# A change to a kernel

A Trainium2 kernel in raw Bass. Each change is traced through the code before it is run; then its result is given, and at the end why.

## The inputs

From the reference program:

~~~python
kernel_name = 'mk_xattn_ffn_d2_seqx_r8_d4d31c'
~~~

The reference program's inputs, by name, type and shape:

~~~text
x: float32 [16, 128, 128]
ctx_1024: float32 [16, 128, 128]
L0_xattn_Wq: float32 [128, 8]
L0_xattn_bq: float32 [8]
L0_xattn_Wout: float32 [128, 128]
L0_xattn_bout: float32 [128]
L0_ffn_fc1_A: float32 [32, 128, 64]
L0_ffn_fc1_B: float32 [32, 64, 512]
L0_ffn_fc2_A: float32 [32, 512, 64]
L0_ffn_fc2_B: float32 [32, 64, 128]
L0_ffn_fc1_logits: float32 [32]
L0_ffn_fc2_logits: float32 [32]
L1_xattn_Wq: float32 [128, 128]
L1_xattn_bq: float32 [128]
L1_xattn_Wk: float32 [128, 128]
L1_xattn_bk: float32 [128]
L1_xattn_Wv: float32 [128, 128]
L1_xattn_bv: float32 [128]
L1_xattn_Wo: float32 [128, 128]
L1_xattn_bo: float32 [128]
L1_ffn_w_r1: float32 [128, 32]
L1_ffn_b_r1: float32 [32]
L1_ffn_w_r2: float32 [32, 8]
L1_ffn_b_r2: float32 [8]
L1_ffn_w_h1: float32 [128, 32]
L1_ffn_b_h1: float32 [32]
L1_ffn_w_h2: float32 [32, 1]
L1_ffn_b_h2: float32 [1]
L1_ffn_expert_w1: float32 [8, 256, 64]
L1_ffn_expert_b1: float32 [8, 64]
L1_ffn_expert_w2: float32 [8, 64, 384]
L1_ffn_expert_b2: float32 [8, 384]
L1_ffn_w_s1: float32 [256, 64]
L1_ffn_b_s1: float32 [64]
L1_ffn_w_s2: float32 [64, 384]
L1_ffn_b_s2: float32 [384]
L1_ffn_shared_weight: float32 []
L1_ffn_w_f1: float32 [128, 256]
L1_ffn_b_f1: float32 [256]
L1_ffn_w_f2: float32 [256, 128]
L1_ffn_b_f2: float32 [128]
L1_ffn_integration_weight: float32 [128]
L1_ffn_mu: float32 [128]
~~~

## The kernel

This version passes the check below. Parts that the changes do not touch are left out, as marked.

~~~python
import numpy as np
import concourse.bass as bass
from concourse import mybir
from contextlib import ExitStack
B, S, D = 16, 128, 128
T = B * S
CH = 512
NCH = T // CH
BPC = CH // S
DH, HEADS = 8, 16
NF = S // 2 + 1
TOPK = int(2 * np.log(256))
PRIM, RANK, FF = 32, 64, 512
KC = PRIM * RANK // 128
FT = FF // 128
E, H, HT = 8, 64, 4
ITER = 2
EPS = 1e-5
NEG = -3.0e38
PACK_A = [("wv", 128, D), ("wq8", 128, DH), ("bq8", 128, DH), ("log1", 128, PRIM), ("log2", 128, PRIM),
          ("wout", 128, D), ("cl", 128, NF), ("sl", 128, NF), ("cf", NF, S), ("sf", NF, S),
          ("a1", NF, 1), ("a2", NF, 1), ("bout", 128, 1), ("ident", 128, 128),
          ("bk", 128, 1), ("wk", 128, D)]
VK = D + DH
VB = CH // VK
VG = -(-B // VB)
PACK_B = [("wq", 128, D), ("wo", 128, D), ("bq", 128, 1), ("bv", 128, 1), ("bo", 128, 1),
# ... lines 28 to 33 left out
def columns(layout):
    at, out = 0, {}
    for name, rows, cols in layout:
        out[name] = (rows, at, cols)
        at += cols
    return out, at
def build(nc, d_xtok, d_xT, d_ctxT, d_packA, d_packB, d_a1, d_b1, d_a2, d_b2, d_out):
    F, BF, U32 = mybir.dt.float32, mybir.dt.bfloat16, mybir.dt.uint32
    ALU, ACT, AX = mybir.AluOpType, mybir.ActivationFunctionType, mybir.AxisListType
    colA, nA = columns(PACK_A)
    colB, nB = columns(PACK_B)
    SCALE = 1.0 / float(np.sqrt(np.float32(D)))
    ctx = ExitStack()
    with ctx:
        def sb(name, shape, dt=F):
            return ctx.enter_context(nc.sbuf_tensor(name, shape, dt))
        sems = {}
        def sem(name):
            if name not in sems:
                sems[name] = ctx.enter_context(nc.semaphore(name))
            return sems[name]
# ... lines 55 to 60 left out
        a1_f = sb("a1", [128, KC * D])
        b1_f = sb("b1", [128, KC * FF])
        a2_f = sb("a2", [128, KC * FF])
        b2_f = sb("b2", [128, KC * D])
# ... lines 65 to 67 left out
        b2 = b2_f[:, :].rearrange("p (k d) -> p k d", k=KC)
        def A(name, a=0, b=None):
            r, at, n = colA[name]
            return pA[0:r, at + a:at + (n if b is None else b)]
        def W(name, a=0, b=None):
            r, at, n = colB[name]
            return pB[0:r, at + a:at + (n if b is None else b)]
        bank = [ctx.enter_context(nc.psum_tensor(f"bank{i}", [128, 512], F)) for i in range(8)]
# ... lines 76 to 114 left out
        bqs = sb("bqs", [128, 1])
# ... lines 116 to 122 left out
        xi = sb("xi", [128, T])
# ... lines 124 to 130 left out
        cf2 = sb("cf2", [128, 2, B])
        idxb = b1_f[:, 0:2 * T].rearrange("p (c a n) -> p c a n", c=NCH, a=2)
        m72 = sb("m72", [96, 2, T], BF)
        cb = hB_f[:, :].rearrange("p (c a n) -> p c a n", c=NCH, a=2)
        onesb = sb("onesb", [96, CH], BF)
        bparts = sb("bparts", [96, 2, 3 * D], BF)
        bhi = a1_f[0:96, 0:9 * D].bitcast(BF).rearrange("p (q i n) -> p q i n", q=3, i=2)
        brem = b2_f[0:96, 0:12 * D].rearrange("p (q i n) -> p q i n", q=2, i=2)
        iwh = sb("iwh", [128, 1])
        bh2h = sb("bh2h", [128, 1])
        vT = a1_f
        hid = a2_f[:, 0:HT * CH].rearrange("p (f n) -> p f n", f=HT)
        hs = kT[0:H, 3 * CH:4 * CH]
        hm = a2_f[:, HT * CH:3 * HT * CH].rearrange("p (a f n) -> p a f n", a=2, f=HT)
        ew = a2_f[:, 3 * HT * CH:4 * HT * CH].rearrange("p (f n) -> p f n", f=4)
# ... lines 146 to 152 left out
        th = zz[:, 2 * CH:3 * CH]
        h1 = zz[0:32, 3 * CH:4 * CH]
        rr = ctxT[:, 3 * CH:4 * CH]
        res = xT
        def ck(c):
            return slice(c * CH, (c + 1) * CH)
        ident = A("ident")
        block = ctx.enter_context(nc.Block())
        def vk_bank(g):
            return bank[2 + g % 2][:, 0:VB * VK].rearrange("p (b n) -> p b n", b=VB)
        STEPS = ITER * NCH
        SLOTS = NCH + 2
        LN = {}
        for t in range(-1, SLOTS):
            for which, c in (("att", t - 1), ("ffn", t + 1), ("rt", t - 2)):
                if 0 <= c < NCH:
# ... lines 169 to 171 left out
        def _(sp):
# ... lines 173 to 179 left out
            for f in range(FT):
                cols = slice(f * 128, (f + 1) * 128)
                sp.dma_start(a2[:, :, cols], d_a2[:, :, cols]).then_inc(sem(f"in_a2_{f}"), 16)
            sp.dma_start(pB[:, :], d_packB).then_inc(sem("in_B"), 16)
            for c in range(NCH):
                sp.wait_ge(sem("res"), c + 1)
                sp.dma_start(d_out[:, ck(c)], res[:, ck(c)]).then_inc(sem("out"), 16)
            sp.wait_ge(sem("out"), 16 * NCH)
        @block.gpsimd
        def _(pool):
# ... lines 190 to 202 left out
            for s in range(STEPS):
# ... lines 204 to 210 left out
                if s >= NCH:
                    pool.wait_ge(sem("v1"), c + 1)
                    if s > NCH:
                        pool.wait_ge(sem("u"), 3 * (s - NCH))
# ... lines 215 to 218 left out
        def _(act):
# ... lines 220 to 236 left out
            act.wait_ge(sem("negmax"), 1)
            act.activation(ecor[:, 0, :], cor[:, 0, :], ACT.Exp, bias=red[:, 6:7]).then_inc(sem("ecor"), 1)
            act.wait_ge(sem("w1_ps"), 1)
            act.activation(w1[:, :], bank[6][:, :], ACT.Copy).then_inc(sem("w1"), 1)
            act.wait_ge(sem("y_ps"), 1)
            act.activation(yb[:, :], bank[4][:, 0:128], ACT.Identity, bias=A("bout")).then_inc(sem("yb"), 1)
            def ln_evac(which, c, dst):
                act.wait_ge(sem("zt_ps"), LN[which, c] + 1)
                act.activation(dst, bank[6][:, :], ACT.Copy).then_inc(sem("z"), 1)
            def z_ffn(c):
                if c >= 2:
                    act.wait_ge(sem("fh_ps"), FT * (c - 1))
                ln_evac("ffn", c, zT[:, c % 2, :])
            def z_att(c):
                if c >= 1:
                    act.wait_ge(sem("q_ps"), c)
                ln_evac("att", c, z3[:, :])
            def gelus(c, tiles):
                for f in tiles:
                    act.wait_ge(sem("fh_ps"), FT * c + f + 1)
                    if c >= 2:
                        act.wait_ge(sem("fo_ps"), c - 1)
                    act.activation(hB[:, c % 2, f, :], bank[2 + f % 2][:, :], ACT.Gelu_apprx_tanh)\
                        .then_inc(sem("fh"), 1)
            def q_evac(c):
                act.wait_ge(sem("q_ps"), c + 1)
                if c >= 2:
                    act.wait_ge(sem("s_ps"), c - 1)
                act.activation(qT[:, c % 2, :], bank[5][:, :], ACT.Identity, bias=bqs[:, 0:1], scale=SCALE)\
                    .then_inc(sem("q"), 1)
            def exps(c):
                act.wait_ge(sem("nmax"), c + 1)
                if c >= 2:
                    act.wait_ge(sem("pn"), c - 1)
                for j in range(BPC):
                    act.activation(prob[:, c % 2, j, :], bank[7][:, j * S:(j + 1) * S], ACT.Exp,
                                   bias=nmax[:, c % 2, j:j + 1], accum_out=psum_[:, c % 2, j:j + 1])\
                        .then_inc(sem("prob"), 1)
            def o_evac(c):
                act.wait_ge(sem("o_ps"), c + 1)
                if c >= 2:
                    act.wait_ge(sem("x3_ps"), c - 1)
                act.activation(oT[:, c % 2, :], bank[7][:, :], ACT.Identity, bias=W("bv"))\
                    .then_inc(sem("o"), 1)
            def r1_gelu(c):
                act.wait_ge(sem("r1_ps"), c + 1)
                if c >= 2:
                    act.wait_ge(sem("lg_ps"), c - 1)
                act.activation(r1[0:32, c % 2, :], bank[4][0:32, :], ACT.Gelu, bias=W("br1"))\
                    .then_inc(sem("r1"), 1)
            def second_exp(c):
                act.wait_ge(sem("dl"), c + 1)
                t = slice(c * BPC, (c + 1) * BPC)
                act.activation(rt[:, 1, t], rt[:, 0, t], ACT.Exp).then_inc(sem("de"), 1)
            def expand_evac(c, ba, bb):
                for k in range(2):
                    act.wait_ge(sem("idx_ps"), 2 * c + k + 1)
                    act.activation(idxb[:, c, k, :], bank[(ba, bb)[k]][:, :], ACT.Copy)\
                        .then_inc(sem("idx"), 1)
            z_ffn(0)
            gelus(0, (0, 1))
            act.wait_ge(sem("w2_ps"), 1)
            act.activation(w2[:, :, :], bank[7][:, :].rearrange("p (a d) -> p a d", a=FT), ACT.Copy)\
                .then_inc(sem("w2"), 1)
            gelus(0, (2, 3))
            act.wait_ge(sem("bqs"), 1)
            act.activation(swc[:, 0:1], W("sw"), ACT.Exp, scale=-1.0).then_inc(sem("swe"), 1)
            for t in range(SLOTS):
                f, a, q, x = (0 <= t - i < NCH for i in range(4))
                if x and not f:
                    second_exp(t - 3)
                    expand_evac(t - 3, 2, 3)
                if f and t:
                    gelus(t, (0, 1))
                if q:
# ... lines 312 to 321 left out
                    z_ffn(t + 1)
                if a:
                    exps(t - 1)
                if x and f:
                    second_exp(t - 3)
                    expand_evac(t - 3, 2, 3)
                if q:
                    ln_evac("rt", t - 2, xi[:, ck(t - 2)])
                    r1_gelu(t - 2)
            second_exp(NCH - 1)
            def refine1(s):
                for j in range(2):
                    act.wait_ge(sem("f1_ps"), 2 * s + j + 1)
                    if s >= 1:
                        act.wait_ge(sem("f2_ps"), s)
                    act.activation(fh[:, j, :], bank[6 + (j + 1) % 2][:, :], ACT.Gelu,
                                   bias=W("bf1", j, j + 1)).then_inc(sem("fhg"), 1)
                act.wait_ge(sem("h1_ps"), s + 1)
                if s >= 1:
                    act.wait_ge(sem("h2_ps"), s)
                act.activation(h1, bank[7][0:32, :], ACT.Gelu, bias=W("bh1")).then_inc(sem("h1"), 1)
            def refine2(s):
                act.wait_ge(sem("h2_ps"), s + 1)
                if s >= 1:
                    act.wait_ge(sem("rr"), 2 * s)
                act.activation(th, bank[7][:, :], ACT.Tanh, bias=bh2h[:, 0:1], scale=0.5)\
                    .then_inc(sem("th"), 1)
            for s in range(STEPS + 1):
                it2 = s >= NCH
                if s < STEPS:
                    for j in range(HT):
                        act.wait_ge(sem("hid_ps"), 5 * s + j + 1)
                        if s >= 1:
                            act.wait_ge(sem("hm"), 8 * (s - 1) + 2 * j + 2)
                        act.activation(hid[:, j, :], bank[6 + j % 2][:, :], ACT.Gelu,
                                       bias=W("eb1", j, j + 1)).then_inc(sem("hid"), 1)
                    act.wait_ge(sem("hid_ps"), 5 * s + 5)
                    if s >= 1:
                        act.wait_ge(sem("g_ps"), 3 * (s - 1) + 1)
                    act.activation(hs, bank[6][0:H, :], ACT.Gelu, bias=W("bs1")).then_inc(sem("hs"), 1)
                if s == 0:
                    expand_evac(NCH - 1, 0, 1)
                else:
                    refine1(s - 1)
                    refine2(s - 1)
# ... lines 367 to 375 left out
                act.wait_ge(sem("ex"), s + 1)
                act.activation(ab[:, :, :], ab[:, :, :], ACT.Ln, bias=1.0).then_inc(sem("ln"), 1)
                for k in range(3):
                    r = 0
                    if it2:
# ... lines 381 to 384 left out
                        act.activation(ta[:, k, :], bank[(2 * k) % 3][:, :], ACT.Tanh, scale=0.5)\
                            .then_inc(sem("ta"), 1)
                    act.wait_ge(sem("g_ps"), 3 * s + k + 1)
                    if s >= 1:
                        act.wait_ge(sem("xn"), s)
# ... lines 390 to 392 left out
        def _(dve):
            chain = [0]
            def link(ins):
                chain[0] += 1
                ins.then_inc(sem("dve_chain"), 1)
                dve.wait_ge(sem("dve_chain"), chain[0])
# ... lines 399 to 493 left out
            for c in range(NCH):
                xv = xT[:, ck(c)].rearrange("p (b h c) -> p b h c", b=BPC, h=HEADS)
                yv = yb[:, c * BPC * DH:(c + 1) * BPC * DH].rearrange("p (b c) -> p b c", b=BPC)\
                    .unsqueeze(2).to_broadcast([128, BPC, HEADS, DH])
                dve.tensor_tensor(xv, xv, yv, ALU.add).then_inc(sem("x1"), 1)
            def ln_stats(which, c):
                n = LN[which, c]
                t = bank[n % 2]
                dve.wait_ge(sem("tok_ps"), n + 1)
                for j in range(BPC):
                    dve.bn_stats(lst[:, n % 2, j, :], t[:, j * D:(j + 1) * D]).then_inc(sem("lst"), 1)
                for j in range(BPC):
                    dve.wait_ge(sem("lst"), BPC * n + j + 1)
                    dve.bn_aggr(lmv[:, n % 2, j, :], lst[:, n % 2, j, :]).then_inc(sem("lmv"), 1)
                dve.wait_ge(sem("lmv"), BPC * (n + 1))
                dve.tensor_scalar(lve[:, n % 2, :], lmv[:, n % 2, :, 1], EPS, None, ALU.add)\
                    .then_inc(sem("lve"), 1)
            def ln_scale(which, c):
                n = LN[which, c]
                t = bank[n % 2]
                dve.wait_ge(sem("lrs"), n + 1)
                if n >= 2:
                    dve.wait_ge(sem("zt_ps"), n - 1)
                for j in range(BPC):
                    dve.tensor_scalar(ztok[:, n % 2, j, :], t[:, j * D:(j + 1) * D], lmv[:, n % 2, j, 0:1],
                                      lrs[:, n % 2, j:j + 1], ALU.subtract, ALU.mult)\
                        .then_inc(sem("ztok"), 1)
            def ffn_add(c):
                dve.wait_ge(sem("fo_ps"), c + 1)
                dve.tensor_tensor(xT[:, ck(c)], bank[4][:, :], xT[:, ck(c)], ALU.add)\
                    .then_inc(sem("x2"), 1)
            def att_max(c):
                dve.wait_ge(sem("s_ps"), c + 1)
                dve.tensor_reduce(nmax[:, c % 2, :], bank[7][:, :].rearrange("p (b k) -> p b k", b=BPC),
                                  AX.X, ALU.max, negate=True).then_inc(sem("nmax"), 1)
            def att_norm(c):
                dve.wait_ge(sem("prob"), BPC * (c + 1))
                link(dve.reciprocal(prec[:, c % 2, :], psum_[:, c % 2, :]))
                if c >= 2:
                    dve.wait_ge(sem("pt_ps"), c - 1)
                dve.tensor_tensor(pn[:, c % 2], prob[:, c % 2],
                                  prec[:, c % 2, :].unsqueeze(2).to_broadcast([128, BPC, S]), ALU.mult)\
                    .then_inc(sem("pn"), 1)
            def att_pt(c):
                dve.wait_ge(sem("pt_ps"), c + 1)
                if c >= 2:
                    dve.wait_ge(sem("o_ps"), c - 1)
                dve.tensor_copy(pT[:, c % 2], bank[5][:, :].rearrange("p (b k) -> p b k", b=BPC))\
                    .then_inc(sem("pT"), 1)
            def att_add(c):
                dve.wait_ge(sem("x3_ps"), c + 1)
                dve.scalar_tensor_tensor(xT[:, ck(c)], bank[5][:, :], W("bo"), xT[:, ck(c)],
                                         ALU.add, ALU.add).then_inc(sem("x3"), 1)
            def route(c):
                t = slice(c * BPC, (c + 1) * BPC)
                dve.wait_ge(sem("lg_ps"), c + 1)
                dve.tensor_copy(lg[:, t, :], bank[4][:, 0:BPC * E].rearrange("p (b e) -> p b e", b=BPC))\
                    .then_inc(sem("lg"), 1)
                dve.wait_ge(sem("lg"), c + 1)
                for b in range(c * BPC, (c + 1) * BPC):
                    dve.max(top[:, b, :], lg[:, b, :]).then_inc(sem("top"), 1)
                for b in range(c * BPC, (c + 1) * BPC):
                    dve.wait_ge(sem("top"), b + 1)
                    dve.max_index(tix[:, b, :], top[:, b, :], lg[:, b, :]).then_inc(sem("tix"), 1)
                dve.tensor_tensor(rt[:, 0, t], top[:, t, 1], top[:, t, 0], ALU.subtract).then_inc(sem("dl"), 1)
                dve.wait_ge(sem("tix"), (c + 1) * BPC)
                dve.tensor_copy(tif[:, t, :], tix[:, t, :]).then_inc(sem("tif"), 1)
            def weigh(c):
                t = slice(c * BPC, (c + 1) * BPC)
                dve.wait_ge(sem("de"), c + 1)
                link(dve.tensor_scalar(rt[:, 2, t], rt[:, 1, t], 1.0, None, ALU.add))
                link(dve.reciprocal(rt[:, 3, t], rt[:, 2, t]))
                link(dve.tensor_tensor(rt[:, 4, t], rt[:, 1, t], rt[:, 3, t], ALU.mult))
                for k in range(2):
                    dve.tensor_scalar(cf2[:, k, t], rt[:, 3 + k, t], swc[:, 3:4], None, ALU.mult)\
                        .then_inc(sem("cf2"), 1)
            def expand_evac(c, ba, bb):
                for k in range(2):
                    dve.wait_ge(sem("idx"), 2 * c + k + 1)
                    dve.tensor_scalar(m72[:, k, ck(c)], idxb[0:96, c, k, :], W("bias_expert"), None,
                                      ALU.is_equal).then_inc(sem("m72"), 1)
                for k in range(2):
                    dve.wait_ge(sem("c_ps"), 2 * c + k + 1)
                    dve.tensor_copy(cb[:, c, k, :], bank[(ba, bb)[k]][:, :]).then_inc(sem("cb"), 1)
            ln_stats("ffn", 0)
            ln_scale("ffn", 0)
            def consts():
                dve.wait_ge(sem("in_B"), 16)
                dve.tensor_scalar(bqs[:, :], W("bq"), SCALE, None, ALU.mult).then_inc(sem("bqs"), 1)
                dve.tensor_scalar(iwh[:, :], W("iw"), 0.5, None, ALU.mult).then_inc(sem("consts"), 1)
                dve.tensor_scalar(bh2h[:, :], W("bh2"), 0.5, None, ALU.mult).then_inc(sem("consts"), 1)
                dve.wait_ge(sem("swe"), 1)
                link(dve.tensor_scalar(swc[:, 1:2], swc[:, 0:1], 1.0, None, ALU.add))
                link(dve.reciprocal(swc[:, 2:3], swc[:, 1:2]))
                link(dve.tensor_scalar(swc[:, 3:4], swc[:, 2:3], -1.0, 1.0, ALU.mult, ALU.add))
            def bias_parts():
                for i, n in enumerate(("eb2", "bs2")):
                    link(dve.tensor_copy(bhi[:, 0, i, :], W(n)))
                    link(dve.tensor_tensor(brem[:, 0, i, :], W(n), bhi[:, 0, i, :], ALU.subtract))
                    link(dve.tensor_copy(bhi[:, 1, i, :], brem[:, 0, i, :]))
                    link(dve.tensor_tensor(brem[:, 1, i, :], brem[:, 0, i, :], bhi[:, 1, i, :], ALU.subtract))
                    link(dve.tensor_copy(bhi[:, 2, i, :], brem[:, 1, i, :]))
                    for q in range(3):
                        p = slice(32 * q, 32 * q + 32)
                        dve.tensor_copy(bparts[p, i, :], bhi[p, q, i, :]).then_inc(sem("bparts"), 1)
            for t in range(SLOTS):
                f, a, q, x = (0 <= t - i < NCH for i in range(4))
                if q:
                    att_pt(t - 2)
# ... lines 603 to 605 left out
                if t + 1 < NCH:
                    ln_stats("ffn", t + 1)
                    ln_scale("ffn", t + 1)
                if t == 0:
                    consts()
                if x and not f:
                    weigh(t - 3)
                    expand_evac(t - 3, 2, 3)
                if q:
                    att_add(t - 2)
                    ln_stats("rt", t - 2)
# ... lines 617 to 620 left out
                if a:
                    att_norm(t - 1)
                if x and f:
                    weigh(t - 3)
                    expand_evac(t - 3, 2, 3)
                if f:
                    ffn_add(t)
                if t == 1:
                    bias_parts()
                if q:
                    route(t - 2)
            weigh(NCH - 1)
            dve.wait_ge(sem("consts"), 2)
            def refine(s):
                c = s % NCH
                dve.wait_ge(sem("f2_ps"), s + 1)
                dve.tensor_scalar(rr, bank[6][:, :], W("bf2"), iwh[:, 0:1], ALU.add, ALU.mult)\
                    .then_inc(sem("rr"), 1)
                dve.wait_ge(sem("rr"), 2 * s + 1)
                dve.wait_ge(sem("th"), s + 1)
                dve.scalar_tensor_tensor(rr, th, 1.0, rr, ALU.add, ALU.mult)\
                    .then_inc(sem("rr"), 1)
                dve.wait_ge(sem("rr"), 2 * s + 2)
                dve.tensor_tensor(xi[:, ck(c)], xi[:, ck(c)], rr, ALU.add).then_inc(sem("xi"), 1)
                if s >= NCH:
                    dve.wait_ge(sem("xi"), s + 1)
                    dve.tensor_tensor(res[:, ck(c)], xi[:, ck(c)], xT[:, ck(c)], ALU.add)\
                        .then_inc(sem("res"), 1)
            for s in range(STEPS):
                c = s % NCH
                it2 = s >= NCH
                if s == 0:
                    dve.wait_ge(sem("z"), 3 * NCH)
                    expand_evac(NCH - 1, 0, 1)
                if s >= 1:
                    dve.wait_ge(sem("ew"), 2 * s)
                dve.tensor_scalar(ew[:, 0, :], xi[:, ck(c)], W("mu"), None, ALU.subtract).then_inc(sem("e0"), 1)
                if it2:
                    dve.tensor_scalar(pw[:, 0, :], vT[:, ck(c)], swc[:, 2:3], None, ALU.mult)\
                        .then_inc(sem("pw0"), 1)
                dve.wait_ge(sem("e0"), s + 1)
                dve.tensor_scalar(ew[:, 1, :], ew[:, 0, :], swc[:, 2:3], None, ALU.mult).then_inc(sem("e1"), 1)
                if s < NCH:
                    dve.wait_ge(sem("idx"), 2 * (c + 1))
                for j in range(HT):
                    dve.wait_ge(sem("hid"), HT * s + j + 1)
                    if s >= 1 and j == 0:
                        dve.wait_ge(sem("g_ps"), 3 * s)
                    for k in range(2):
                        dve.scalar_tensor_tensor(hm[:, k, j, :], idxb[:, c, k, :], W("tile_expert", j, j + 1),
                                                 hid[:, j, :], ALU.is_equal, ALU.mult)\
                            .then_inc(sem("hm"), 1)
                if s >= 1:
                    refine(s - 1)
                dve.wait_ge(sem("ln"), s + 1)
# ... lines 676 to 700 left out
                else:
# ... lines 702 to 707 left out
                    dve.scalar_tensor_tensor(vT[:, ck(c)], sm[:, 0, :], -1.0, sm[:, 2, :],
                                             ALU.mult, ALU.subtract).then_inc(sem("v1"), 1)
                dve.wait_ge(sem("y"), 3 * s + 3)
                link(dve.tensor_tensor(tg[:, 0, :], tg[:, 0, :], tg[:, 1, :], ALU.add))
# ... lines 712 to 718 left out
        def _(pe):
            def mm(out, lhsT, rhs, start=True, stop=True):
                return pe.matmul(out, lhsT, rhs, start=start, stop=stop)
# ... lines 722 to 736 left out
            for c in range(NCH):
                if c >= 2:
                    pe.wait_ge(sem("k"), c - 1)
                mm(bank[6 + c % 2][:, :], A("wk"), ctxT[:, ck(c)]).then_inc(sem("k_ps"), 1)
            pe.wait_ge(sem("in_x"), 16)
            for b in range(B):
# ... lines 743 to 749 left out
            mm(bank[5][0:NF, 0:128], reB[:, 0, :], A("cf"), stop=False)
            mm(bank[5][0:NF, 0:128], reB[:, 1, :], A("sf"), start=False).then_inc(sem("cor_ps"), 1)
            pe.wait_ge(sem("a1s"), 1)
            pe.wait_ge(sem("k"), NCH)
# ... lines 754 to 760 left out
            mm(bank[4][:, 0:128], cw[:, 0, :], ab_f[:, 2, :], stop=False)
            mm(bank[4][:, 0:128], cw[:, 1, :], ab_f[:, 3, :], start=False).then_inc(sem("y_ps"), 1)
            def compose_w2(f):
                pe.wait_ge(sem(f"in_a2_{f}"), 16)
                for k in range(KC):
                    last = mm(bank[7][:, f * D:(f + 1) * D], a2[:, k, f * 128:(f + 1) * 128], b2[:, k, :],
                              start=k == 0, stop=k == KC - 1)
                if f == FT - 1:
                    last.then_inc(sem("w2_ps"), 1)
            def ln_tok(which, c, ready):
                n = LN[which, c]
                pe.wait_ge(sem(ready), c + 1)
                if n >= 2:
                    pe.wait_ge(sem("ztok"), BPC * (n - 1))
                for j in range(BPC):
                    t = c * BPC + j
                    last = pe.transpose(bank[n % 2][:, j * 128:(j + 1) * 128], xT[:, t * 128:(t + 1) * 128],
                                        ident)
                last.then_inc(sem("tok_ps"), 1)
            def ln_zt(which, c):
                n = LN[which, c]
                pe.wait_ge(sem("ztok"), BPC * (n + 1))
                if n == 0:
                    pe.wait_ge(sem("w1"), 1)
                else:
                    pe.wait_ge(sem("z"), n)
                for j in range(BPC):
                    last = pe.transpose(bank[6][:, j * 128:(j + 1) * 128], ztok[:, n % 2, j, :], ident)
                last.then_inc(sem("zt_ps"), 1)
            def ffn_up(c, tiles):
                pe.wait_ge(sem("z"), LN["ffn", c] + 1)
                for f in tiles:
                    n = FT * c + f
                    if n >= 2:
                        pe.wait_ge(sem("fh"), n - 1)
                    mm(bank[2 + f % 2][:, :], w1[:, f * 128:(f + 1) * 128], zT[:, c % 2, :])\
                        .then_inc(sem("fh_ps"), 1)
            def ffn_down(c):
                if c >= 1:
                    pe.wait_ge(sem("x2"), c)
                if c >= 3:
                    pe.wait_ge(sem("lg"), c - 2)
                for f in range(FT):
                    pe.wait_ge(sem("fh"), FT * c + f + 1)
                    last = mm(bank[4][:, :], w2[:, f, :], hB[:, c % 2, f, :],
                              start=f == 0, stop=f == FT - 1)
                last.then_inc(sem("fo_ps"), 1)
            def q_proj(c):
                pe.wait_ge(sem("z"), LN["att", c] + 1)
                if c >= 1:
                    pe.wait_ge(sem("x3"), c)
                mm(bank[5][:, :], W("wq"), z3[:, :]).then_inc(sem("q_ps"), 1)
            def scores(c):
                pe.wait_ge(sem("q"), c + 1)
                if c >= 1:
                    pe.wait_ge(sem("o"), c)
                for j in range(BPC):
                    b = c * BPC + j
                    last = mm(bank[7][:, j * S:(j + 1) * S], qT[:, c % 2, j * S:(j + 1) * S],
                              kT[:, b * S:(b + 1) * S])
                last.then_inc(sem("s_ps"), 1)
            def probs_t(c):
                pe.wait_ge(sem("pn"), c + 1)
                for j in range(BPC):
                    last = pe.transpose(bank[5][:, j * S:(j + 1) * S], pn[:, c % 2, j, :], ident)
                last.then_inc(sem("pt_ps"), 1)
            def att_v(c):
                pe.wait_ge(sem("pT"), c + 1)
                for j in range(BPC):
                    b = c * BPC + j
                    last = mm(bank[7][:, j * S:(j + 1) * S], vtok[:, b, :], pT[:, c % 2, j, :])
                last.then_inc(sem("o_ps"), 1)
            def att_out(c):
                pe.wait_ge(sem("o"), c + 1)
                mm(bank[5][:, :], W("wo"), oT[:, c % 2, :]).then_inc(sem("x3_ps"), 1)
            def router1(c):
                pe.wait_ge(sem("z"), LN["rt", c] + 1)
                pe.wait_ge(sem("x2"), min(c + 3, NCH))
                if c >= 1:
                    pe.wait_ge(sem("lg"), c)
                mm(bank[4][0:32, :], W("wr1"), xi[:, ck(c)]).then_inc(sem("r1_ps"), 1)
            def router2(c):
                pe.wait_ge(sem("r1"), c + 1)
                for j in range(BPC):
                    last = mm(bank[4][:, j * E:(j + 1) * E], r1[:, c % 2, j * 128:(j + 1) * 128], W("wr2"))
                last.then_inc(sem("lg_ps"), 1)
            def expand(c, ba, bb):
                pe.wait_ge(sem("tif"), c + 1)
                for k in range(2):
                    for j in range(BPC):
                        t = c * BPC + j
                        last = pe.transpose(bank[(ba, bb)[k]][:, j * 128:(j + 1) * 128],
                                            tif[:, t, k:k + 1].to_broadcast([128, 128]), ident)
                    last.then_inc(sem("idx_ps"), 1)
                pe.wait_ge(sem("cf2"), 2 * (c + 1))
                for k in range(2):
                    pe.wait_ge(sem("idx"), 2 * c + k + 1)
                    for j in range(BPC):
                        t = c * BPC + j
                        last = pe.transpose(bank[(ba, bb)[k]][:, j * 128:(j + 1) * 128],
                                            cf2[:, k, t:t + 1].to_broadcast([128, 128]), ident)
                    last.then_inc(sem("c_ps"), 1)
            pe.wait_ge(sem("cw"), 1)
            pe.wait_ge(sem("v"), VG)
            pe.wait_ge(sem("b2s"), 1)
            compose_w2(0)
            ln_tok("ffn", 0, "x1")
            compose_w2(1)
            ln_zt("ffn", 0)
            compose_w2(2)
            ffn_up(0, (0, 1))
            compose_w2(3)
            ffn_up(0, (2, 3))
            pe.wait_ge(sem("w2"), 1)
            for t in range(SLOTS):
                f, a, q, x = (0 <= t - i < NCH for i in range(4))
                if t == 1:
                    pe.wait_ge(sem("in_B"), 16)
                if t == 2:
                    pe.wait_ge(sem("r1one"), 1)
                if q:
                    probs_t(t - 2)
                if a:
                    ln_tok("att", t - 1, "x2")
                if t + 1 < NCH:
                    ln_tok("ffn", t + 1, "x1")
                if x and not f:
                    pe.wait_ge(sem("cb"), 2 * (t - 3))
                    expand(t - 3, 2, 3)
                if f and t:
# ... lines 891 to 911 left out
                    expand(t - 3, 2, 3)
                if f:
                    ffn_down(t)
                if q:
                    ln_zt("rt", t - 2)
                if q:
                    router1(t - 2)
# ... lines 919 to 924 left out
            def expert_out(s, k, part, out, last_of=None):
                c = s % NCH
                cols = slice(part * D, (part + 1) * D)
                src = m72[:, k - 1, ck(c)] if k else onesb[:, :]
                mm(out, bparts[:, 0 if k else 1, cols], src, stop=False)
                if k == 0:
                    return mm(out, W("ws2", part * D, (part + 1) * D), hs, start=False)
                for j in range(HT):
                    last = mm(out, W("ew2", j * 3 * D + part * D, j * 3 * D + (part + 1) * D),
                              hm[:, k - 1, j, :], start=False, stop=j == HT - 1)
                return last
            def refine_a(s):
                pe.wait_ge(sem("xn"), s + 1)
                for j in range(2):
                    pe.wait_ge(sem("hid"), HT * min(s + 2, STEPS))
                    if j == 1:
                        pe.wait_ge(sem("hs"), min(s + 2, STEPS))
                    mm(bank[6 + (j + 1) % 2][:, :], W("wf1", j * 128, (j + 1) * 128), xn)\
                        .then_inc(sem("f1_ps"), 1)
                pe.wait_ge(sem("fhg"), 2 * s + 1)
                mm(bank[7][0:32, :], W("wh1"), xn).then_inc(sem("h1_ps"), 1)
            def refine_b(s):
                pe.wait_ge(sem("fhg"), 2 * s + 2)
                for j in range(2):
                    last = mm(bank[6][:, :], W("wf2", j * 128, (j + 1) * 128), fh[:, j, :],
                              start=j == 0, stop=j == 1)
                last.then_inc(sem("f2_ps"), 1)
                pe.wait_ge(sem("h1"), s + 1)
                mm(bank[7][:, :], W("wh2").to_broadcast([32, 128]), h1).then_inc(sem("h2_ps"), 1)
            for s in range(STEPS):
                c, it2 = s % NCH, s >= NCH
                if it2:
                    pe.wait_ge(sem("xi"), s - NCH + 1)
                    pe.wait_ge(sem("v1"), s - NCH + 1)
                for j in range(HT + 1):
                    out = bank[6 + j % 2][:, :] if j < HT else bank[6][0:H, :]
                    name, wd, M = ("ew1", E * H, 128) if j < HT else ("ws1", H, H)
                    o = j * 128 if j < HT else 0
                    if j >= 2:
                        pe.wait_ge(sem("hid"), HT * s + j - 1)
                    elif s == 1:
                        pe.wait_ge(sem("hs"), 1)
                    elif s >= 2:
                        if j == 0:
                            pe.wait_ge(sem("rr"), 2 * (s - 1) - 1)
                        else:
                            pe.wait_ge(sem("th"), s - 1)
                    last = mm(out, W(name, o, o + M), xi[:, ck(c)], stop=not it2)
                    if it2:
                        last = mm(out, W(name, wd + o, wd + o + M), vT[:, ck(c)], start=False)
                    last.then_inc(sem("hid_ps"), 1)
                if s >= 1:
                    refine_a(s - 1)
                else:
                    expand(NCH - 1, 0, 1)
                    pe.wait_ge(sem("cb"), 2 * NCH)
                pe.wait_ge(sem("hs"), s + 1)
                for k in range(3):
                    if s >= 1:
                        pe.wait_ge(sem("sp"), 3 * (s - 1) + k + 1)
                    if k:
                        pe.wait_ge(sem("hm"), 8 * s + (8 if k == 2 else 7))
                    expert_out(s, k, 1, bank[3 + k][:, :]).then_inc(sem("b_ps"), 1)
                    if k == 1 and s >= 1:
                        refine_b(s - 1)
                for k in range(3):
                    if it2:
                        q = s - NCH
                        if k == 0:
# ... lines 994 to 1005 left out
                    elif s >= 1:
                        pe.wait_ge(sem("tg"), 3 * (s - 1) + k + 1)
                    expert_out(s, k, 2, bank[(2 * k + 1) % 3][:, :]).then_inc(sem("g_ps"), 1)
            refine_a(STEPS - 1)
            refine_b(STEPS - 1)
def kernel(**inputs):
# ... lines 1012 to 1015 left out
    def col(a, rows=128):
        return np.ascontiguousarray(a.reshape(-1, rows).T)
    def rep(a):
        return np.ascontiguousarray(np.broadcast_to(a.reshape(1, -1), (128, a.size)))
# ... lines 1020 to 1025 left out
                  "tile_expert": 2 * np.arange(HT)[None, :] + (np.arange(128)[:, None] >= H),
                  "bias_expert": np.arange(96)[:, None] % 32}
    shape_only = {k: v.astype(f32) for k, v in shape_only.items()}
    def thrice(a):
        out = np.zeros((96, a.shape[1]), f32)
        for q in range(3):
            out[32 * q:32 * q + a.shape[0]] = a
        return out
# ... lines 1034 to 1042 left out
        ew1=x("expert_w1").reshape(E, 2, D, H).transpose(2, 1, 0, 3).reshape(D, -1),
        eb1=col(x("expert_b1")),
        ew2=x("expert_w2").reshape(HT, 128, 3 * D).transpose(1, 0, 2).reshape(128, -1),
        eb2=thrice(x("expert_b2")),
        ws1=x("w_s1").reshape(2, D, H).transpose(1, 0, 2).reshape(D, -1), bs1=col(x("b_s1"), H),
# ... lines 1048 to 1050 left out
    def pack(layout):
        at, total = columns(layout)
        out = np.zeros((128, total), f32)
        for name, (rows, a, cols) in at.items():
            out[0:rows, a:a + cols] = parts[name]
        return out
    def rows(a):
        return np.ascontiguousarray(a.reshape(KC, 128, -1).transpose(1, 0, 2))
# ... lines 1059 to 1070 left out
    args = [nc.dram_tensor(k, a.shape, mybir.dt.from_np(a.dtype), kind="ExternalInput").ap()
            for k, a in arrays.items()]
    out = nc.dram_tensor("outT", (D, T), mybir.dt.float32, kind="ExternalOutput").ap()
# ... lines 1074 to 1078 left out
~~~

## The check

Each version is built for the chip and then run in the instruction-level simulator with its race detector on. The run must end, and the outputs must be finite and agree with the reference within bounds. A version can fail by a data race, a semaphore race, a deadlock, NaN or inf, wrong values, a read of memory that it has not written, or a refusal by the build. The simulator fills memory that was never written with NaN and refuses most reads of bytes that still belong to an earlier tile. The race detector takes semaphore waits and drains, with what follows from them, as order. Queue order serves between TensorE's matmuls and transposes, except in the row-tile case below; on another engine it does not order a compute instruction's write after an earlier compute instruction's read, whatever the distance. It also counts as data races, when nothing orders them, two engines on one PSUM bank and 32-partition quadrant, reads included; two matmuls from different row tiles of one tiling mode into one bank and quadrant; and two Pool instructions in which different Q7 cores both read or both write the same 16 partitions, the cores being counted from each operand's start partition. A wait on an engine's compute instruction covers its earlier compute instructions. Most reads of SBUF or PSUM bytes last written under another tensor's name are refused, padding included.

## Change 1, to the kernel above

~~~diff
--- before.py
+++ after.py
@@ -158,6 +158,8 @@
             return slice(c * CH, (c + 1) * CH)
         ident = A("ident")
         block = ctx.enter_context(nc.Block())
+        def hid_bank(s, j):
+            return bank[(2 if s == 0 else 6) + j % 2]
         def vk_bank(g):
             return bank[2 + g % 2][:, 0:VB * VK].rearrange("p (b n) -> p b n", b=VB)
         STEPS = ITER * NCH
@@ -260,6 +262,8 @@
                         .then_inc(sem("fh"), 1)
             def q_evac(c):
                 act.wait_ge(sem("q_ps"), c + 1)
+                if c == 0:
+                    act.wait_ge(sem("bqs"), 1)
                 if c >= 2:
                     act.wait_ge(sem("s_ps"), c - 1)
                 act.activation(qT[:, c % 2, :], bank[5][:, :], ACT.Identity, bias=bqs[:, 0:1], scale=SCALE)\
@@ -293,18 +297,28 @@
                     act.wait_ge(sem("idx_ps"), 2 * c + k + 1)
                     act.activation(idxb[:, c, k, :], bank[(ba, bb)[k]][:, :], ACT.Copy)\
                         .then_inc(sem("idx"), 1)
+            def hidden_gelus(s):
+                for j in range(HT):
+                    act.wait_ge(sem("hid_ps"), 5 * s + j + 1)
+                    if s >= 1:
+                        act.wait_ge(sem("hm"), 8 * (s - 1) + 2 * j + 2)
+                    act.activation(hid[:, j, :], hid_bank(s, j)[:, :], ACT.Gelu,
+                                   bias=W("eb1", j, j + 1)).then_inc(sem("hid"), 1)
+                act.wait_ge(sem("hid_ps"), 5 * s + 5)
+                if s >= 1:
+                    act.wait_ge(sem("g_ps"), 3 * (s - 1) + 1)
+                act.activation(hs, hid_bank(s, 0)[0:H, :], ACT.Gelu, bias=W("bs1")).then_inc(sem("hs"), 1)
             z_ffn(0)
             gelus(0, (0, 1))
             act.wait_ge(sem("w2_ps"), 1)
             act.activation(w2[:, :, :], bank[7][:, :].rearrange("p (a d) -> p a d", a=FT), ACT.Copy)\
                 .then_inc(sem("w2"), 1)
             gelus(0, (2, 3))
-            act.wait_ge(sem("bqs"), 1)
+            act.wait_ge(sem("in_B"), 16)
             act.activation(swc[:, 0:1], W("sw"), ACT.Exp, scale=-1.0).then_inc(sem("swe"), 1)
             for t in range(SLOTS):
                 f, a, q, x = (0 <= t - i < NCH for i in range(4))
                 if x and not f:
-                    second_exp(t - 3)
                     expand_evac(t - 3, 2, 3)
                 if f and t:
                     gelus(t, (0, 1))
@@ -322,9 +336,12 @@
                     z_ffn(t + 1)
                 if a:
                     exps(t - 1)
+                if x:
+                    second_exp(t - 3)
                 if x and f:
-                    second_exp(t - 3)
                     expand_evac(t - 3, 2, 3)
+                if t == SLOTS - 1:
+                    hidden_gelus(0)
                 if q:
                     ln_evac("rt", t - 2, xi[:, ck(t - 2)])
                     r1_gelu(t - 2)
@@ -349,16 +366,8 @@
             for s in range(STEPS + 1):
                 it2 = s >= NCH
                 if s < STEPS:
-                    for j in range(HT):
-                        act.wait_ge(sem("hid_ps"), 5 * s + j + 1)
-                        if s >= 1:
-                            act.wait_ge(sem("hm"), 8 * (s - 1) + 2 * j + 2)
-                        act.activation(hid[:, j, :], bank[6 + j % 2][:, :], ACT.Gelu,
-                                       bias=W("eb1", j, j + 1)).then_inc(sem("hid"), 1)
-                    act.wait_ge(sem("hid_ps"), 5 * s + 5)
                     if s >= 1:
-                        act.wait_ge(sem("g_ps"), 3 * (s - 1) + 1)
-                    act.activation(hs, bank[6][0:H, :], ACT.Gelu, bias=W("bs1")).then_inc(sem("hs"), 1)
+                        hidden_gelus(s)
                 if s == 0:
                     expand_evac(NCH - 1, 0, 1)
                 else:
@@ -567,14 +576,26 @@
                 for k in range(2):
                     dve.tensor_scalar(cf2[:, k, t], rt[:, 3 + k, t], swc[:, 3:4], None, ALU.mult)\
                         .then_inc(sem("cf2"), 1)
-            def expand_evac(c, ba, bb):
+            def slot_masks(c):
                 for k in range(2):
                     dve.wait_ge(sem("idx"), 2 * c + k + 1)
                     dve.tensor_scalar(m72[:, k, ck(c)], idxb[0:96, c, k, :], W("bias_expert"), None,
                                       ALU.is_equal).then_inc(sem("m72"), 1)
+            def slot_weights(c, ba, bb):
                 for k in range(2):
                     dve.wait_ge(sem("c_ps"), 2 * c + k + 1)
                     dve.tensor_copy(cb[:, c, k, :], bank[(ba, bb)[k]][:, :]).then_inc(sem("cb"), 1)
+            def hidden_masked(s):
+                c = s % NCH
+                dve.wait_ge(sem("idx"), 2 * (c + 1))
+                for j in range(HT):
+                    dve.wait_ge(sem("hid"), HT * s + j + 1)
+                    if s >= 1 and j == 0:
+                        dve.wait_ge(sem("g_ps"), 3 * s)
+                    for k in range(2):
+                        dve.scalar_tensor_tensor(hm[:, k, j, :], idxb[:, c, k, :], W("tile_expert", j, j + 1),
+                                                 hid[:, j, :], ALU.is_equal, ALU.mult)\
+                            .then_inc(sem("hm"), 1)
             ln_stats("ffn", 0)
             ln_scale("ffn", 0)
             def consts():
@@ -582,6 +603,7 @@
                 dve.tensor_scalar(bqs[:, :], W("bq"), SCALE, None, ALU.mult).then_inc(sem("bqs"), 1)
                 dve.tensor_scalar(iwh[:, :], W("iw"), 0.5, None, ALU.mult).then_inc(sem("consts"), 1)
                 dve.tensor_scalar(bh2h[:, :], W("bh2"), 0.5, None, ALU.mult).then_inc(sem("consts"), 1)
+            def shared_share():
                 dve.wait_ge(sem("swe"), 1)
                 link(dve.tensor_scalar(swc[:, 1:2], swc[:, 0:1], 1.0, None, ALU.add))
                 link(dve.reciprocal(swc[:, 2:3], swc[:, 1:2]))
@@ -596,6 +618,8 @@
                     for q in range(3):
                         p = slice(32 * q, 32 * q + 32)
                         dve.tensor_copy(bparts[p, i, :], bhi[p, q, i, :]).then_inc(sem("bparts"), 1)
+            consts()
+            bias_parts()
             for t in range(SLOTS):
                 f, a, q, x = (0 <= t - i < NCH for i in range(4))
                 if q:
@@ -606,11 +630,8 @@
                 if t + 1 < NCH:
                     ln_stats("ffn", t + 1)
                     ln_scale("ffn", t + 1)
-                if t == 0:
-                    consts()
                 if x and not f:
-                    weigh(t - 3)
-                    expand_evac(t - 3, 2, 3)
+                    slot_masks(t - 3)
                 if q:
                     att_add(t - 2)
                     ln_stats("rt", t - 2)
@@ -621,15 +642,22 @@
                 if a:
                     att_norm(t - 1)
                 if x and f:
+                    slot_masks(t - 3)
+                if x:
                     weigh(t - 3)
-                    expand_evac(t - 3, 2, 3)
                 if f:
                     ffn_add(t)
-                if t == 1:
-                    bias_parts()
+                if t == 0:
+                    shared_share()
+                if t == SLOTS - 1:
+                    hidden_masked(0)
+                if x:
+                    slot_weights(t - 3, 2, 3)
                 if q:
                     route(t - 2)
             weigh(NCH - 1)
+            slot_masks(NCH - 1)
+            slot_weights(NCH - 1, 0, 1)
             dve.wait_ge(sem("consts"), 2)
             def refine(s):
                 c = s % NCH
@@ -649,9 +677,6 @@
             for s in range(STEPS):
                 c = s % NCH
                 it2 = s >= NCH
-                if s == 0:
-                    dve.wait_ge(sem("z"), 3 * NCH)
-                    expand_evac(NCH - 1, 0, 1)
                 if s >= 1:
                     dve.wait_ge(sem("ew"), 2 * s)
                 dve.tensor_scalar(ew[:, 0, :], xi[:, ck(c)], W("mu"), None, ALU.subtract).then_inc(sem("e0"), 1)
@@ -660,16 +685,8 @@
                         .then_inc(sem("pw0"), 1)
                 dve.wait_ge(sem("e0"), s + 1)
                 dve.tensor_scalar(ew[:, 1, :], ew[:, 0, :], swc[:, 2:3], None, ALU.mult).then_inc(sem("e1"), 1)
-                if s < NCH:
-                    dve.wait_ge(sem("idx"), 2 * (c + 1))
-                for j in range(HT):
-                    dve.wait_ge(sem("hid"), HT * s + j + 1)
-                    if s >= 1 and j == 0:
-                        dve.wait_ge(sem("g_ps"), 3 * s)
-                    for k in range(2):
-                        dve.scalar_tensor_tensor(hm[:, k, j, :], idxb[:, c, k, :], W("tile_expert", j, j + 1),
-                                                 hid[:, j, :], ALU.is_equal, ALU.mult)\
-                            .then_inc(sem("hm"), 1)
+                if s >= 1:
+                    hidden_masked(s)
                 if s >= 1:
                     refine(s - 1)
                 dve.wait_ge(sem("ln"), s + 1)
@@ -852,6 +869,7 @@
                         last = pe.transpose(bank[(ba, bb)[k]][:, j * 128:(j + 1) * 128],
                                             tif[:, t, k:k + 1].to_broadcast([128, 128]), ident)
                     last.then_inc(sem("idx_ps"), 1)
+            def expand_weights(c, ba, bb):
                 pe.wait_ge(sem("cf2"), 2 * (c + 1))
                 for k in range(2):
                     pe.wait_ge(sem("idx"), 2 * c + k + 1)
@@ -860,6 +878,28 @@
                         last = pe.transpose(bank[(ba, bb)[k]][:, j * 128:(j + 1) * 128],
                                             cf2[:, k, t:t + 1].to_broadcast([128, 128]), ident)
                     last.then_inc(sem("c_ps"), 1)
+            def hidden(s):
+                c, it2 = s % NCH, s >= NCH
+                if it2:
+                    pe.wait_ge(sem("xi"), s - NCH + 1)
+                    pe.wait_ge(sem("v1"), s - NCH + 1)
+                for j in range(HT + 1):
+                    out = hid_bank(s, j)[:, :] if j < HT else hid_bank(s, 0)[0:H, :]
+                    name, wd, M = ("ew1", E * H, 128) if j < HT else ("ws1", H, H)
+                    o = j * 128 if j < HT else 0
+                    if j >= 2:
+                        pe.wait_ge(sem("hid"), HT * s + j - 1)
+                    elif s == 1:
+                        pe.wait_ge(sem("z"), 3 * NCH)
+                    elif s >= 2:
+                        if j == 0:
+                            pe.wait_ge(sem("rr"), 2 * (s - 1) - 1)
+                        else:
+                            pe.wait_ge(sem("th"), s - 1)
+                    last = mm(out, W(name, o, o + M), xi[:, ck(c)], stop=not it2)
+                    if it2:
+                        last = mm(out, W(name, wd + o, wd + o + M), vT[:, ck(c)], start=False)
+                    last.then_inc(sem("hid_ps"), 1)
             pe.wait_ge(sem("cw"), 1)
             pe.wait_ge(sem("v"), VG)
             pe.wait_ge(sem("b2s"), 1)
@@ -867,6 +907,7 @@
             ln_tok("ffn", 0, "x1")
             compose_w2(1)
             ln_zt("ffn", 0)
+            ln_tok("ffn", 1, "x1")
             compose_w2(2)
             ffn_up(0, (0, 1))
             compose_w2(3)
@@ -882,7 +923,7 @@
                     probs_t(t - 2)
                 if a:
                     ln_tok("att", t - 1, "x2")
-                if t + 1 < NCH:
+                if t and t + 1 < NCH:
                     ln_tok("ffn", t + 1, "x1")
                 if x and not f:
                     pe.wait_ge(sem("cb"), 2 * (t - 3))
@@ -912,6 +953,10 @@
                     expand(t - 3, 2, 3)
                 if f:
                     ffn_down(t)
+                if t == SLOTS - 1:
+                    hidden(0)
+                if x and t < SLOTS - 1:
+                    expand_weights(t - 3, 2, 3)
                 if q:
                     ln_zt("rt", t - 2)
                 if q:
@@ -953,31 +998,12 @@
                 mm(bank[7][:, :], W("wh2").to_broadcast([32, 128]), h1).then_inc(sem("h2_ps"), 1)
             for s in range(STEPS):
                 c, it2 = s % NCH, s >= NCH
-                if it2:
-                    pe.wait_ge(sem("xi"), s - NCH + 1)
-                    pe.wait_ge(sem("v1"), s - NCH + 1)
-                for j in range(HT + 1):
-                    out = bank[6 + j % 2][:, :] if j < HT else bank[6][0:H, :]
-                    name, wd, M = ("ew1", E * H, 128) if j < HT else ("ws1", H, H)
-                    o = j * 128 if j < HT else 0
-                    if j >= 2:
-                        pe.wait_ge(sem("hid"), HT * s + j - 1)
-                    elif s == 1:
-                        pe.wait_ge(sem("hs"), 1)
-                    elif s >= 2:
-                        if j == 0:
-                            pe.wait_ge(sem("rr"), 2 * (s - 1) - 1)
-                        else:
-                            pe.wait_ge(sem("th"), s - 1)
-                    last = mm(out, W(name, o, o + M), xi[:, ck(c)], stop=not it2)
-                    if it2:
-                        last = mm(out, W(name, wd + o, wd + o + M), vT[:, ck(c)], start=False)
-                    last.then_inc(sem("hid_ps"), 1)
+                if s >= 1:
+                    hidden(s)
                 if s >= 1:
                     refine_a(s - 1)
                 else:
                     expand(NCH - 1, 0, 1)
-                    pe.wait_ge(sem("cb"), 2 * NCH)
                 pe.wait_ge(sem("hs"), s + 1)
                 for k in range(3):
                     if s >= 1:
@@ -987,6 +1013,9 @@
                     expert_out(s, k, 1, bank[3 + k][:, :]).then_inc(sem("b_ps"), 1)
                     if k == 1 and s >= 1:
                         refine_b(s - 1)
+                if s == 0:
+                    expand_weights(NCH - 1, 0, 1)
+                    pe.wait_ge(sem("cb"), 2 * NCH)
                 for k in range(3):
                     if it2:
                         q = s - NCH
~~~

### Trace

1. Hunks in order.
 - `hid_bank(s, j)`: step 0's hidden tiles go to banks 2/3, later steps to 6/7.
 - ACT: `bqs` wait moved into `q_evac(0)`; `hidden_gelus` factored out; the `swc` Exp now waits `in_B`; `second_exp` placed later in the slot; `hidden_gelus(0)` in the last slot; main loop calls it for s >= 1.
 - DVE: `expand_evac` split into `slot_masks` and `slot_weights`; `hidden_masked` factored out; `shared_share` split from `consts`; `consts()` and `bias_parts()` moved before the slot loop (`a1_f`, `b2_f`, `bparts`); last-slot and tail calls reordered; wait `z >= 3*NCH` removed.
 - PE: `expand` split, giving `expand_weights`; `hidden(s)` factored out, with s == 1 waiting on `z`; `ln_tok("ffn", 1)` moved ahead of `compose_w2(2)`; `hidden(0)` at the last slot; `expand_weights` only for `t < SLOTS - 1`, and again at s == 0 for c = 3.

2. Constants: NCH = 4, BPC = 4, SLOTS = 6, STEPS = 8, FT = 4, KC = 16. In the slot loop f holds for t = 0..3, a for 1..4, q for 2..5 and x for 3..5. LN gives ffn0 = 0, ffn1 = 1, att0 = 2, ffn2 = 3.

3. ACT's `bqs`. Is the bias written before `q_evac(0)` reads it? `consts` increments `bqs` with that write, and `q_evac(0)` waits for 1. Later calls follow that wait on the same queue. The Exp reads `W("sw")` in `pB`, guarded by `in_B >= 16`. Both close.

4. `shared_share` runs at DVE t = 0 and waits `swe >= 1`; ACT reaches that Exp after `gelus(0, (2, 3))`. Those gelus need PE's `ffn_up(0)`, which needs `ztok`, incremented before the slot loop. No cycle arises here. `weigh`, the first printed reader of `swc[:, 3:4]`, runs at t = 3, behind `link`.

5. `ln_tok("ffn", 1)` writes bank 1 after `x1 >= 2`; n = 1 has no `ztok` wait. Earlier users of bank 1 are partly left out (kernel), so that reuse is not judged. The number n = 1 still follows n = 0, and the guarded call `if t and t + 1 < NCH` avoids a second issue.

6. `bias_parts` moved. What does it write? `brem = b2_f[0:96, 0:12 * D]`: partitions 0..95, columns 0..1535 fp32. The lines `link(dve.tensor_tensor(brem[:, 0, i, :], ...))` and its q = 1 twin write it. `b2 = b2_f[:, :].rearrange("p (k d) -> p k d", k=KC)` is the same tensor, so columns 0..1535 are k = 0..11. `compose_w2(f)` reads `b2[:, k, :]` as the moving operand for every k = 0..15 and every f = 0..3. The byte overlap is real: each f reads all that `brem` covers.

7. Is DVE ordered after those reads? Its order is `ln_stats("ffn", 0)` (waits `tok_ps >= 1`), `ln_scale("ffn", 0)` (waits `lrs >= 1`), `consts()` (waits `in_B >= 16`), then `bias_parts()`, whose only waits are `link`'s own `dve_chain`. PE's order is `compose_w2(0)`, `ln_tok("ffn", 0)`, `compose_w2(1)`, `ln_zt("ffn", 0)`, `ln_tok("ffn", 1)`, `compose_w2(2)`, `ffn_up(0, (0, 1))`, `compose_w2(3)`. The `tok_ps` increment covers only `compose_w2(0)`.

8. Could `lrs` or `in_B` carry the later reads? `ln_zt("ffn", 0)` waits `ztok >= 4`, and `ztok` is incremented by `ln_scale` only after `lrs`. So `lrs` cannot depend on `compose_w2(2)` or `(3)`, which come after that wait, without a cycle. In the printed SP tail the `pB` DMA simply follows the a2 DMAs with no wait between them, and a DMA landing says nothing of PE's reads of `b2`. The semaphore that would prove them done, `w2_ps`, is incremented on `compose_w2(3)`'s last matmul and waited for by ACT, not by DVE here.

9. Could the reverse order hold, with PE reading after `bias_parts`? PE waits `in_a2_f`, `ztok`, `w1`, `x1`, `z` and `fh`; none is incremented after `bias_parts`' first write among the values needed by `compose_w2(2)`. Nothing orders the pair either way. In the old place, t == 1, DVE had passed `ffn_add(1)`'s `fo_ps` wait, after every `compose_w2`. The Trainium skill's overview states that engines run in parallel and synchronise only through semaphores, so the move leaves a write-after-read data race, and `w2` could be formed from `eb2` remainders.

10. Last slot, PE t = 5: `expand(2, 2, 3)` writes idx to banks 2/3, then `hidden(0)` writes them with no wait for j < 2. Is the evacuation ordered? DVE does `slot_masks(2)` (`idx >= 6`) before `att_add(3)` increments `x3`. PE must issue the router's `ln_tok` before the printed `ln_zt("rt", 3)`; its call is left out (kernel). If it waits on `x3` and precedes `hidden(0)`, this closes; the printed lines do not settle it.

11. `expand_weights` trips: t = 3 gives c = 0 and t = 4 gives c = 1; at t = 5 the condition `t < SLOTS - 1` is 5 < 5, false, so c = 2 is skipped. The only other call is c = 3 at s == 0. The left-out lines are unchanged, and the name is new, so they cannot call it. `c_ps` stands at 4.

12. DVE t = 5 calls `slot_weights(2, 2, 3)`, which waits `c_ps >= 5`, ahead of `route(3)`. PE's next `c_ps` increment is in `expand_weights(3, 0, 1)`, after `expand(3)` waits `tif >= 4`, which `route(3)` supplies. DVE and PE wait on each other: a certain deadlock if the run gets that far.

13. Weighing. Two faults are certain. The `b2_f` race is met in the prologue, during weight composition; the deadlock comes only in the last attention slot, much later. The race rests on missing order and not on timing, so the detector should meet it first. The forecast is a data race on `b2_f` between DVE's `brem` writes and PE's `compose_w2` reads, with the missing `expand_weights(2)` as the fault behind it.

Verdict before the run: it fails with a data race (chance of passing: 2 in 100).

### Result

The version failed with a data race.

~~~text
RaceCondition: Single-core race (core 0)
WRITE(b2) without proper synchronization with prior op READ(b2) which is PE instruction #106, but this WRITE is only synchronized with PE instructions through #81.
Prior Instruction I-2016 :  PE Matmult wait:S[in_a2_2]>=16 out=[dt.float32@bank7_set+256:[[512, 128], [1, 128]]] in=[dt.float32@b2_set:[[2048, 128], [1, 128]], dt.float32@a2_set+256:[[8192, 128], [1, 128]]] start_tensor_calc=True stop_tensor_calc=False tile_size=(128, 128) tile_position=(0, 0) 
Current Instruction I-921 : DVE TensorTensor wait:S[dve_chain]>=16 out=[dt.float32@b2_set:[[2048, 96], [1, 384]]] in=[dt.float32@pB_set+2899:[[4703, 96], [1, 384]], dt.bfloat16@a1_set:[[4096, 96], [1, 384]]] op=AluOpType.subtract  update:S[dve_chain]++1
~~~

## Trying a fix

Steps 6 to 8 found it: PE #106 is `compose_w2(2)` at k = 0 (`in_a2_2`, `bank7_set+256`), and DVE I-921 is `brem[:, 0, 0, :]`. DVE needs `w2_ps`. Steps 11 and 12's deadlock is mended too, with an `hs` wait protecting banks 2 and 3.

~~~diff
--- before.py
+++ after.py
@@ -620,4 +620,5 @@
                         dve.tensor_copy(bparts[p, i, :], bhi[p, q, i, :]).then_inc(sem("bparts"), 1)
             consts()
+            dve.wait_ge(sem("w2_ps"), 1)
             bias_parts()
             for t in range(SLOTS):
@@ -956,5 +957,6 @@
                 if t == SLOTS - 1:
                     hidden(0)
-                if x and t < SLOTS - 1:
+                    pe.wait_ge(sem("hs"), 1)
+                if x:
                     expand_weights(t - 3, 2, 3)
                 if q:
~~~

`w2_ps` covers every `compose_w2` read, and PE reaches it without later DVE work. The last slot now supplies `c_ps` 6 before `slot_weights(2, 2, 3)`; `hs` proves ACT has read both hidden banks before the transposes overwrite them, and its Gelus need only `hidden(0)`. Left-out users of bank 1 before the early `ln_tok("ffn", 1)`, and the left-out waits before `hidden(0)`, remain the main risks. A pass is more likely than not. Chance of passing: 80 in 100.

The patched version passed the check.

The pass bears out both repairs together; neither hunk was run alone, and the patched version was not run on a chip. The patch cures the race and the deadlock. It gives up some overlap: DVE stays behind `compose_w2(3)` before `bias_parts()`, and PE waits for step 0's `hs` in the last slot. A private scratch for `brem` would be another place to mend the race. The risks named for left-out lines did not show.

## Why change 1 failed

The deciding rule, that engines run in parallel and only semaphores order them, is in the Trainium skill's overview. In the starting kernel `bias_parts()` followed `ffn_add(1)`, whose `fo_ps >= 2` came after every `compose_w2`; that wait was enough to protect `b2_f`.

The second fault has its own rule: a wait is met only if enough increments can come before it, without first needing work behind that same wait. In the starting kernel `expand` issued both sets of transposes for every chunk, so `c_ps` always got its two increments.

A chip could be harmed by the race: a write landing first would put bias remainders into `w2`.

The trace in hindsight. The forecast was right. Steps 6 to 9 decided it: the `b2_f` overlap, `tok_ps` covering only `compose_w2(0)`, and no later order between PE and DVE. The message confirms that pair.

Step 12's deadlock stood in the code but was not run, since the race stopped the run before the last slot. The patched version lacks it, since `if x:` restores `expand_weights(2, 2, 3)`. Steps 5 and 10 rested on left-out lines; the patch leaves those orders as they were, and its pass reports no race there.

To carry over. When a block using scratch aliased onto a weight tensor is moved earlier, find which semaphore wait at its old place came after that tensor's last read, and check that the new place has an equivalent. When a helper is split in two, count the calls of each half against the waits that they feed.
